# A change to a kernel

A Trainium2 kernel in raw Bass. Each change is traced through the code before it is run; then its result is given, and at the end why.

## The inputs

From the reference program:

~~~python
kernel_name = 'mk_macaron_d4_jaxref_r8_6fdff7'
~~~

The reference program's inputs, by name, type and shape:

~~~text
L0_attn_inputs: float32 [16, 256, 128]
L0_attn_key_param_tokens: float32 [512, 128]
L0_attn_value_param_tokens: float32 [512, 128]
L0_ffn_router_w: float32 [8, 128]
L0_ffn_w1: float32 [8, 256, 128]
L0_ffn_b1: float32 [8, 256]
L0_ffn_w2: float32 [8, 128, 256]
L0_ffn_b2: float32 [8, 128]
L1_attn_Wq: float32 [128, 128]
L1_attn_bq: float32 [128]
L1_attn_Wk: float32 [128, 128]
L1_attn_bk: float32 [128]
L1_attn_Wv: float32 [128, 128]
L1_attn_bv: float32 [128]
L1_attn_Wo: float32 [128, 128]
L1_attn_bo: float32 [128]
L1_ffn_Wr: float32 [128, 2]
L1_ffn_br: float32 [2]
L1_ffn_Wg: float32 [128, 8]
L1_ffn_bg: float32 [8]
L1_ffn_W1: float32 [8, 128, 512]
L1_ffn_b1: float32 [8, 512]
L1_ffn_W2: float32 [8, 512, 128]
L1_ffn_b2: float32 [8, 128]
L1_ffn_D1: float32 [128, 512]
L1_ffn_d1b: float32 [512]
L1_ffn_D2: float32 [512, 128]
L1_ffn_d2b: float32 [128]
L2_attn_Wq: float32 [128, 128]
L2_attn_Wk: float32 [128, 128]
L2_attn_Wv: float32 [128, 128]
L2_attn_Wo: float32 [128, 128]
L2_ffn_router_weight: float32 [16, 128]
L2_ffn_router_bias: float32 [16]
L2_ffn_w_gate: float32 [16, 64, 128]
L2_ffn_w_up: float32 [16, 64, 128]
L2_ffn_w_down: float32 [16, 128, 64]
L3_attn_Wq: float32 [128, 128]
L3_attn_Wk: float32 [128, 128]
L3_attn_Wv: float32 [128, 128]
L3_ffn_W1: float32 [512, 128]
L3_ffn_b1: float32 [512]
L3_ffn_W2: float32 [128, 512]
L3_ffn_b2: float32 [128]
~~~

## The kernel

This version passes the check below. Parts that the changes do not touch are left out, as marked.

~~~python
from contextlib import ExitStack
import numpy as np
import concourse.bass as bass
from concourse import mybir
F32 = mybir.dt.float32
F32R = mybir.dt.float32r
U32 = mybir.dt.uint32
BF16 = mybir.dt.bfloat16
ALU = mybir.AluOpType
ACT = mybir.ActivationFunctionType
AX = mybir.AxisListType
P = 128
D = 128
B, T = 16, 256
TOK = B * T
CH = 512
NT = CH // P
NC = TOK // CH
# ... lines 19 to 29 left out
GLU = dict(kind="glu", name="glu", n=8, ne=8, act=ACT.Silu, route="grouped", coef=0.5)
# ... lines 31 to 34 left out
def columns(parts):
    at, out = 0, {}
    for name, width in parts:
        out[name] = (at, width)
        at += width
    return out, at
# ... lines 41 to 43 left out
WB_COLS, WB_N = columns([("w1", 36 * D), ("w2", 36 * D)])
WA_COLS, WA_N = columns([("gate", 8 * D), ("up", 8 * D), ("down", 8 * D), ("router2", D), ("sel2", 8 * D),
                         ("wq2", D), ("wk2", D), ("wv2", D), ("wo2", D),
                         ("wq3", D), ("wk3", D), ("wv3", D), ("pad", D)])
W3_N = 8 * D
B_PIECE = WB_N // (3 * NC)
A_PIECE = WA_N // NC
assert B_PIECE * 3 * NC == WB_N and A_PIECE * NC == WA_N
C_COLS, C_N = columns([("ident", P), ("iota", 16), ("bias2", 16), ("b1_0", 16), ("b2_0", 8),
# ... lines 53 to 66 stand in the diff
        def sb(name, shape, dt=F32):
            return ctx.enter_context(nc.sbuf_tensor(name, shape, dt))
        def sem(name):
            return ctx.enter_context(nc.semaphore(name))
        x = sb("x", [P, TOK])
        z_hi, z_lo = sb("z_hi", [P, 2, CH], F32R), sb("z_lo", [P, 2, CH], F32R)
# ... lines 73 to 89 left out
        h_hi, h_lo = sb("h_hi", [P, 3, CH], F32R), sb("h_lo", [P, 3, CH], F32R)
        gain = sb("gain", [P, 2, CH])
        scaled = sb("scaled", [P, 2, CH])
        yT = sb("yT", [P, CH])
        z_tok = sb("z_tok", [P, NT, D])
        stats = sb("stats", [P, NT, 6])
# ... lines 96 to 110 left out
        cs = sb("cs", [P, NT, 32])
# ... lines 112 to 117 left out
        cT = sb("cT", [32, 2, CH], F32R)
# ... lines 119 to 132 left out
        bank = [ctx.enter_context(nc.psum_tensor(f"bank{i}", [P, CH], F32)) for i in range(8)]
        h_bank = [bank[0], bank[1], bank[4]]
        y_bank = [bank[2], bank[3]]
        gain_bank = bank[5]
# ... lines 137 to 147 left out
        z_done, zT_done, zhi_done, zlo_done = sem("z_done"), sem("zT_done"), sem("zhi_done"), sem("zlo_done")
        logits_done, lgT_done, back_done = sem("logits_done"), sem("lgT_done"), sem("back_done")
        route_step, exp_done, csT_done, cT_done = sem("route_step"), sem("exp_done"), sem("csT_done"), sem("cT_done")
        up_done, act_done = sem("up_done"), sem("act_done")
        hi_by_act, hi_by_dve, lo_done = sem("hi_by_act"), sem("hi_by_dve"), sem("lo_done")
        gain_mm, gain_done = sem("gain_mm"), sem("gain_done")
        y_done, scaled_done = sem("y_done"), sem("scaled_done")
        added = sem("added")
        yT_done, turned, x_done = sem("yT_done"), sem("turned"), sem("x_done")
# ... lines 157 to 163 left out
        glu_mm, silu_done, glu_uv, glu_h, glu_hi, glu_lo, glu_y = [sem(n) for n in (
# ... lines 165 to 171 left out
        def wait(eng, s, value):
            if isinstance(value, int) and value <= 0:
                return
            eng.wait_ge(s, value)
# ... lines 176 to 182 left out
        PAIRS = [before(L, lambda y: y["n"] if y["kind"] == "glu" else 0) for L in range(NL + 1)]
        GLUS = [before(L, lambda y: 1 if y["kind"] == "glu" else 0) for L in range(NL + 1)]
        PATS = [before(L, lambda y: 1 if y["kind"] == "pattention" else 0) for L in range(NL + 1)]
# ... lines 186 to 188 left out
        class Job:
            def __init__(self, L, c, u, pair=0):
                self.L, self.c, self.u, self.pair, self.y = L, c, u, pair, layers[L]
                self.J = L * NC + c
                self.R = ROUTED[L] + c
                n, ne = self.y["n"], self.y["ne"]
                self.tiles = TILES[L] + c * n
                self.half_tiles = TILES[L] // 2 + c * (n // 2)
                self.experts = EXPERTS[L] + c * ne
                self.gains = GAINS[L] + c * ne
                self.adds = ADDS[L] + c * (ne - 1)
                self.rsteps = RSTEPS[L] + c * R_STEPS.get(self.y["route"], 0)
        def job_first(job):
            return isinstance(job.c, int) and job.c == 0
# ... lines 203 to 211 stand in the diff
            return job.tiles
        def behind(job, prev, k, lag):
            if k >= lag:
                return job, k - lag
            if joined(job):
                return prev, prev.y["n"] + k - lag
            return None, 0
        def tail(job, after, lag):
            return 0 if after is not None and joined(after) else lag
        YT = [before(L, lambda y: 0 if y["kind"] == "ffn" and y["route"] else 1) for L in range(NL + 1)]
        def each_job(eng, main):
            for L in range(NL):
                def pair(c0, number):
                    for u in range(2):
                        c = c0 + u
                        job = Job(L, c, u, number)
                        if u == 1:
                            prev = Job(L, c0, 0)
                        elif isinstance(c0, int) and c0 == 0:
                            prev = Job(L - 1, NC - 1, 1) if L else None
                        else:
                            prev = Job(L, c0 - 1, 1)
                        if prev is not None and prev.y["kind"] == "retention":
                            prev = None
                        if isinstance(c, int) and c == NC - 1:
                            after = Job(L + 1, 0, 0) if L + 1 < NL else None
                        else:
                            after = Job(L, c + 1, 1 - u)
                        main(job, prev, after)
                pair(0, 0)
                with eng.Fori(1, NC // 2 - 1) as i:
                    pair(i * 2, i)
                pair(NC - 2, NC // 2 - 1)
        def hook_names(after):
            names = list(HOOKS) if after is not None else ["fin"]
            return names if after is None or after.y["route"] else names[:5]
# ... lines 248 to 251 left out
            return out
        def attention_hooks(job, after):
            groups = SEQ * job.y["heads"] // job.y["per"]
            names = hook_names(after)
            return spread(names[:5], groups), names[5:]
# ... lines 257 to 264 stand in the diff
            return out
        def weights(job, part, k):
            name = job.y["name"]
            if name == "ff0":
                a = W0_COLS[f"{part}_{k // 2}"][0] + (k % 2) * P
                return w0_hi[:, a:a + P], w0_lo[:, a:a + P]
            if name == "ff3":
                a = (0 if part == "w1" else 512) + k * P
                return w3_hi[:, a:a + P], w3_lo[:, a:a + P]
            if name == "ff1":
                a = WB_COLS[part][0] + k * P
                return wb_hi[:, a:a + P], wb_lo[:, a:a + P]
            raise ValueError(name)
# ... lines 278 to 296 left out
        def _(sp):
# ... lines 298 to 303 left out
            for i, (src, at, n) in enumerate(FIRST):
                if i >= 2:
                    sp.wait_ge(first_piece_split, i - 1)
                sp.dma_start(stage[:, i % 2, 0:n], {"ws": ws, "w0": w0}[src][:, at:at + n]).then_inc(first_piece_in[i % 2], 16)
# ... lines 308 to 329 left out
        def _(pool):
# ... lines 331 to 338 left out
            def rstd_of(job):
                pool.wait_ge(mean_done, job.J + 1)
                nc.gpsimd.tensor_tensor(var_eps[:, :], mean_var[:, :, 1], eps[:, :], ALU.add).then_inc(eps_added, 1)
                pool.wait_ge(eps_added, job.J + 1)
                wait(pool, z_done, job.J)
                nc.gpsimd.tensor_tensor(rstd[:, :], var_eps[:, :], minus_half[:, :], ALU.pow).then_inc(rstd_done, 1)
            def split_piece(number, slot, of_slot, hi, lo, n):
                w = stage[:, slot, 0:n]
                pool.wait_ge(piece_in[slot], of_slot * 16)
# ... lines 348 to 350 left out
            def weights_ahead(job):
                if job.L < 3 and NL > 3:
                    at = bass.ds(job.J * B_PIECE, B_PIECE)
                    split_piece(job.J, job.u, (job.L * NC // 2) + job.pair + 1, wb_hi[:, at], wb_lo[:, at], B_PIECE)
                if job.L == 5 and NL > 6:
                    at = bass.ds(job.c * A_PIECE, A_PIECE)
                    split_piece(job.c + 3 * NC, job.u, (3 * NC // 2) + job.pair + 1, wa_hi[:, at], wa_lo[:, at], A_PIECE)
            def add_expert(job, e):
# ... lines 359 to 369 stand in the diff
                    per = y["n"] // y["ne"]
                    hooks = hooks_at(job, after, TILE_AT)
                    for k in range(y["n"] + tail(job, after, 3)):
                        of, tile = behind(job, prev, k, 3)
                        if y["route"] and of is not None and tile % per == per - 1 and tile >= per:
                            add_expert(of, tile // per)
                        if k < y["n"] and "stats" in hooks[k]:
# ... lines 377 to 379 left out
                elif y["kind"] == "pattention":
                    pool.wait_ge(pa_squares, (PATS[job.L] + job.c) * NT + NT)
                    nc.gpsimd.tensor_tensor(norm[:, :], norm[:, :], per_key[:, :], ALU.mult).then_inc(pa_mean, 1)
                    pool.wait_ge(pa_mean, PATS[job.L] + job.c + 1)
                    nc.gpsimd.tensor_tensor(norm[:, :], norm[:, :], minus_half[:, :], ALU.pow).then_inc(pa_norm, 1)
                    if after is not None:
                        rstd_of(after)
                    weights_ahead(job)
                elif y["kind"] == "attention":
                    keys_of_heads(job, after)
                elif y["kind"] == "retention":
# ... lines 391 to 401 stand in the diff
            def keys_of_heads(job, after):
                y = job.y
                groups = SEQ * y["heads"] // y["per"]
                hooks, late_hooks = attention_hooks(job, after)
                G = GROUPS[job.L] + job.c * groups
# ... lines 407 to 409 left out
                for g in range(groups):
                    if y["heads"] > 1:
# ... lines 412 to 417 left out
                        nc.gpsimd.tensor_tensor(gain[:, g % 2, :].rearrange("p (h t) -> p h t", h=2), pool_k, hm,
                                                ALU.mult).then_inc(at_keys, 1)
# ... lines 420 to 424 left out
        def _(act):
            def hook(h, after):
                if h == "zsplit":
                    act.wait_ge(zT_done, after.J + 1)
                    nc.scalar.activation(z_hi[:, after.u, :], turn_bank[:, :], ACT.Copy).then_inc(zhi_done, 1)
                elif h == "logitsT":
                    act.wait_ge(logits_done, after.R + 1)
                    bias = {"ff0": "rb0", "ff1": "rb1", "glu": "rb2"}[after.y["name"]]
                    nc.scalar.activation(lgT[0:32, :], route_bank[0:32, :], ACT.Identity,
                                         bias=const(bias, 32)).then_inc(lgT_done, 1)
                elif h == "rx":
                    route = after.y["route"]
                    w = R_WIDTH[route]
                    act.wait_ge(route_step, after.rsteps + R_BEFORE_EXP[route])
                    src = lg if route == "grouped" else masked
                    nc.scalar.activation(ex[:, :, 0:w], src[:, :, 0:w],
                                         ACT.Sigmoid if route == "grouped" else ACT.Exp).then_inc(exp_done, 1)
                elif h == "cT":
                    act.wait_ge(csT_done, after.R + 1)
                    nc.scalar.activation(cT[:, after.u, :], route_bank[0:32, :], ACT.Copy).then_inc(cT_done, 1)
            def tile(job, k):
# ... lines 446 to 448 left out
                m = slot(job, k)
                bias = const({"ff0": "b1_0", "ff1": "b1_1", "ff3": "b1_3"}[y["name"]], P, k, k + 1)
                nc.scalar.activation(hidden[:, m, :], h_bank[m][:, :], y["act"], bias=bias).then_inc(act_done, 1)
                if k % 2 == 0:
                    act.wait_ge(act_done, job.tiles + k + 1)
# ... lines 454 to 461 stand in the diff
                    per = y["n"] // y["ne"]
                    hooks = hooks_at(job, after, TILE_AT)
                    for k in range(y["n"] + tail(job, after, 2)):
                        if k < y["n"]:
                            tile(job, k)
                        of, at = behind(job, prev, k, 2)
                        if y["route"] and of is not None and at % per == 0:
                            gain_of(of, at // per)
                        if k < y["n"]:
                            for h in hooks[k]:
                                hook(h, after)
                elif y["kind"] == "pattention":
                    n0 = PATS[job.L] + job.c
                    hooks = spread(hook_names(after), 6)
                    for h in hooks[0]:
                        hook(h, after)
                    for t in range(NT):
                        act.wait_ge(pa_logits, n0 * NT + t + 1)
                        if t == 0:
                            wait(act, pa_norm, n0)
                            wait(act, pa_turned, n0 * NT)
                            wait(act, pa_gelu, n0 * NT)
# ... lines 484 to 487 left out
                    act.wait_ge(pa_norm, n0 + 1)
                    for t in range(NT):
                        nc.scalar.activation(pat_rows(t), bank[t][:, :], ACT.Gelu, scale=norm[:, t:t + 1]).then_inc(pa_gelu, 1)
                    for k in range(4):
                        act.wait_ge(pa_turned, n0 * NT + k + 1)
                        nc.scalar.activation(h_hi[:, k % 3, :], bank[4 + k % 2][:, :], ACT.Copy).then_inc(pa_hi, 1)
# ... lines 494 to 502 left out
                elif y["kind"] == "retention":
                    if job_first(job):
                        act.wait_ge(yT_done, YT[job.L])
                    act.wait_ge(rt_proj, job.c * 3 + 1)
                    wait(act, rt_kv, job.c)
                    nc.scalar.activation(gain[:, 0, :], bank[0][:, :], ACT.Copy).then_inc(rt_keys, 1)
                    act.wait_ge(rt_proj, job.c * 3 + 2)
                    nc.scalar.activation(h_hi[:, 0, :], bank[1][:, :], ACT.Copy).then_inc(rt_vhi, 1)
                    act.wait_ge(rt_proj, job.c * 3 + 3)
                    nc.scalar.activation(queries[:, bass.ds(job.c * CH, CH)], bank[2][:, :], ACT.Copy).then_inc(rt_queries, 1)
                    for h in hook_names(after):
                        hook(h, after)
                elif y["kind"] == "glu":
                    n0 = PAIRS[job.L] + job.c * y["n"]
# ... lines 517 to 536 stand in the diff
            def attention(job, after):
                y = job.y
                heads, per = y["heads"], y["per"]
                groups = SEQ * heads // per
                A = ATTS[job.L] + job.c
                G = GROUPS[job.L] + job.c * groups
                hooks, late_hooks = attention_hooks(job, after)
# ... lines 544 to 546 left out
                for i, name in enumerate(("bq", "bk")):
# ... lines 548 to 550 left out
                    if heads > 1:
                        nc.scalar.activation(scaled[:, i, :], bank[i][:, :], ACT.Identity, bias=const(name)).then_inc(at_qk, 1)
                    else:
                        nc.scalar.activation(scaled[:, i, :], bank[i][:, :], ACT.Copy).then_inc(at_qk, 1)
                def turned_out(g):
                    act.wait_ge(at_turned, G + g + 1)
                    wait(act, at_pv, G + g - 1)
                    nc.scalar.activation(turned_p[:, g % 2, 0:2 * per * P], bank[4][:, 0:2 * per * P], ACT.Copy).then_inc(at_out_a, 1)
                for g in range(groups):
# ... lines 560 to 565 left out
                    for qb in range(2):
                        for h in range(per):
                            keys = (qb + 1) * P
                            at = h * P if qb == 0 else per * P + h * 2 * P
# ... lines 570 to 580 left out
                wait(act, turned, job.J)
                nc.scalar.activation(yT[:, :], bank[7][:, :], ACT.Copy).then_inc(at_raw, 1)
                act.wait_ge(at_back, A + 1)
                nc.scalar.activation(h_hi[:, 0, :], bank[5][:, :], ACT.Copy).then_inc(at_hi, 1)
# ... lines 585 to 592 left out
        def _(dve):
            routing = []
            def hook(h, prev, after):
                if h == "fin" and prev is not None:
                    dve.wait_ge(turned, prev.J + 1)
                    at = bass.ds(prev.c * CH, CH)
                    nc.vector.scalar_tensor_tensor(out=x[:, at], in0=turn_bank[:, :], scalar=prev.y["coef"],
                                                   in1=x[:, at], op0=ALU.mult, op1=ALU.add).then_inc(x_done, 1)
                elif h == "stats":
                    if after.L:
                        wait(dve, x_done, after.J - NC + 1)
                    elif isinstance(after.c, int) and after.c == 0:
                        dve.wait_ge(first_in, 16)
                    else:
                        dve.wait_ge(rest_in, 16)
                    wait(dve, mean_done, after.J)
                    for t in range(NT):
                        ins = nc.vector.bn_stats(stats[:, t, :], x[:, bass.ds(after.c * CH + t * D, D)])
                    ins.then_inc(stats_done, 1)
                    dve.wait_ge(stats_done, after.J + 1)
                    wait(dve, z_done, after.J)
                    carry_wait()
                    for t in range(NT):
                        ins = nc.vector.bn_aggr(mean_var[:, t, :], stats[:, t, :])
                    ins.then_inc(mean_done, 1)
                elif h == "z":
                    dve.wait_ge(rstd_done, after.J + 1)
                    wait(dve, zT_done, after.J)
                    for t in range(NT):
                        ins = nc.vector.tensor_scalar(z_tok[:, t, :], x[:, bass.ds(after.c * CH + t * D, D)],
                                                      mean_var[:, t, 0:1], rstd[:, t:t + 1], ALU.subtract, ALU.mult)
                    ins.then_inc(z_done, 1)
                elif h == "zsplit":
                    dve.wait_ge(zhi_done, after.J + 1)
                    nc.vector.tensor_tensor(z_lo[:, after.u, :], turn_bank[:, :], z_hi[:, after.u, :].bitcast(F32),
                                            ALU.subtract).then_inc(zlo_done, 1)
                elif h == "r1":
                    route_first(after)
                elif h == "r2a":
                    routing.append(route_second(after))
                    next(routing[-1])
                elif h in ("r2b", "r2c"):
                    next(routing[-1])
                elif h == "r2d":
                    assert next(routing[-1], None) is None
# ... lines 638 to 676 left out
            def route_second(job):
# ... lines 678 to 732 left out
                wait(dve, csT_done, job.R)
                nc.vector.tensor_copy(cs[:, :, 0:16], cs_r[:, :, :].bitcast(F32))
                step(nc.vector.tensor_tensor(cs[:, :, 16:32], cw[:, :, :], cs_r[:, :, :].bitcast(F32), ALU.subtract))
                assert count[0] == R_STEPS[kind], (kind, count[0])
            def tile(job, k):
                m = slot(job, k)
                if k % 2 == 0:
                    dve.wait_ge(hi_by_act, job.half_tiles + k // 2 + 1)
                else:
                    dve.wait_ge(act_done, job.tiles + k + 1)
                    nc.vector.tensor_copy(h_hi[:, m, :], hidden[:, m, :]).then_inc(hi_by_dve, 1)
                    dve.wait_ge(hi_by_dve, job.half_tiles + k // 2 + 1)
                nc.vector.tensor_tensor(h_lo[:, m, :], hidden[:, m, :], h_hi[:, m, :].bitcast(F32),
                                        ALU.subtract).then_inc(lo_done, 1)
            def scale_expert(job, e):
                y = job.y
                dve.wait_ge(y_done, job.experts + e + 1)
# ... lines 750 to 764 stand in the diff
                    per = y["n"] // y["ne"]
                    hooks = hooks_at(job, after, TILE_AT)
                    for k in range(y["n"] + tail(job, after, 3)):
                        if k < y["n"]:
                            tile(job, k)
                        of, at = behind(job, prev, k, 3)
                        if of is not None and at % per == per - 1:
                            scale_expert(of, at // per)
                        if k < y["n"]:
                            for h in hooks[k]:
                                hook(h, prev, after)
                elif y["kind"] == "pattention":
                    n0 = PATS[job.L] + job.c
                    hooks = spread(hook_names(after), 6)
# ... lines 779 to 781 left out
                    for k in range(4):
                        dve.wait_ge(pa_hi, n0 * NT + k + 1)
                        nc.vector.tensor_tensor(h_lo[:, k % 3, :], bank[4 + k % 2][:, :], h_hi[:, k % 3, :].bitcast(F32),
                                                ALU.subtract).then_inc(pa_lo, 1)
                        for h in hooks[2 + k]:
                            hook(h, prev, after)
                    dve.wait_ge(pa_y, n0 + 1)
                    wait(dve, turned, job.J)
                    nc.vector.tensor_copy(yT[:, :], bank[0][:, :]).then_inc(yT_done, 1)
                elif y["kind"] == "attention":
# ... lines 792 to 794 left out
                elif y["kind"] == "retention":
                    retention(job, prev, after)
                elif y["kind"] == "glu":
                    n0 = PAIRS[job.L] + job.c * y["n"]
                    hooks = hooks_at(job, after)
                    for k in range(y["n"]):
# ... lines 801 to 816 stand in the diff
                                        ALU.subtract).then_inc(glu_lo, 1)
            def ternary_weights():
                count = [0]
                def step(ins):
                    count[0] += 1
# ... lines 822 to 824 left out
                step(nc.vector.tensor_scalar(w_size[:, 2:4], bank[7][:, 0:2], 1.0 / (4 * D * D), 1e-8, ALU.mult, ALU.max))
                nc.vector.tensor_scalar(w_size[:, 4:6], w_size[:, 2:4], 0.5, None, ALU.mult)
                step(nc.vector.tensor_scalar(w_size[:, 6:8], w_size[:, 2:4], -0.5, None, ALU.mult))
                for m in range(2):
# ... lines 829 to 831 left out
                    at = slice(512 * m, 512 * (m + 1))
# ... lines 833 to 840 left out
            def retention(job, prev, after):
# ... lines 842 to 846 left out
                nc.vector.tensor_tensor(h_lo[:, 0, :], bank[1][:, :], h_hi[:, 0, :].bitcast(F32), ALU.subtract).then_inc(rt_vlo, 1)
# ... lines 848 to 850 left out
                nc.vector.tensor_tensor(scaled[:, 0, :], bank[3][:, :], gain[:, 0, :], ALU.mult).then_inc(rt_kv, 1)
                dve.wait_ge(rt_kv, c + 1)
                for b in range(SEQ):
                    nc.vector.tensor_tensor(moments[:, 0, :], moments[:, 0, :], scaled[:, 0, b * T:(b + 1) * T],
                                            ALU.add).then_inc(rt_moment, 1)
# ... lines 856 to 860 left out
            def retention_end(job):
                nc.vector.tensor_tensor_scan(states[:, 1:T], decay[:, 1:T], moments[:, 0, 1:T], 0.0,
                                             ALU.mult, ALU.add).then_inc(rt_scan, 1)
# ... lines 864 to 869 left out
                with dve.Fori(0, NC) as c:
                    J = job.L * NC + c
                    at = bass.ds(c * CH, CH)
                    dve.wait_ge(turned, J)
                    nc.vector.tensor_tensor(yT[:, :].rearrange("p (b t) -> p b t", b=SEQ),
                                            queries[:, at].rearrange("p (b t) -> p b t", b=SEQ),
                                            states_t[:, :].rearrange("p (o t) -> p o t", o=1).broadcast_to([P, SEQ, T]),
                                            ALU.mult).then_inc(yT_done, 1)
                    dve.wait_ge(turned, J + 1)
                    nc.vector.tensor_tensor(x[:, at], turn_bank[:, :], x[:, at], ALU.add).then_inc(x_done, 1)
            def attention(job, prev, after):
# ... lines 881 to 885 left out
                hooks, late_hooks = attention_hooks(job, after)
                scale = float(D // heads) ** -0.5
                values, turned_p = attention_buffers(job)
# ... lines 889 to 953 left out
            for i, (src, at, n) in enumerate(FIRST):
                hi, lo = {"ws": (ws_hi, ws_lo), "w0": (w0_hi, w0_lo)}[src]
                dve.wait_ge(first_piece_in[i % 2], 16 * (i // 2 + 1))
                nc.vector.tensor_copy(hi[:, at:at + n], stage[:, i % 2, 0:n]).then_inc(first_piece_hi, 1)
# ... lines 958 to 964 left out
            last = Job(NL - 1, NC - 1, 1)
            hook("fin", last, None)
        @block.tensor
        def _(pe):
            def product(out, w, z, start, stop):
                (w_hi, w_lo), (a_hi, a_lo) = w, z
                nc.tensor.matmul(out, w_hi, a_hi, start=start, stop=False)
                nc.tensor.matmul(out, w_hi, a_lo, start=False, stop=False)
                return nc.tensor.matmul(out, w_lo, a_hi, start=False, stop=stop)
            def hook(h, prev, after):
                if h == "fin" and prev is not None:
                    if prev.y["kind"] == "ffn" and prev.y["route"]:
                        pe.wait_ge(added, prev.adds + prev.y["ne"] - 1)
                    else:
                        pe.wait_ge(yT_done, YT[prev.L] + prev.c + 1)
                    pe.wait_ge(zlo_done, prev.J + (3 if after is not None else 1 if job_is_last(prev) else 2))
                    for t in range(NT):
                        ins = nc.tensor.transpose(turn_bank[:, t * P:(t + 1) * P], yT[:, t * P:(t + 1) * P], ident)
                    ins.then_inc(turned, 1)
                elif h == "zT":
                    pe.wait_ge(z_done, after.J + 1)
                    if after.y["kind"] == "retention" and not job_first(after):
                        pe.wait_ge(x_done, after.L * NC - (isinstance(after.c, int) and after.c == 1))
                    else:
                        wait(pe, x_done, after.J - 2)
                    for t in range(NT):
                        ins = nc.tensor.transpose(turn_bank[:, t * P:(t + 1) * P], z_tok[:, t, :], ident)
                    ins.then_inc(zT_done, 1)
                elif h == "logits":
                    pe.wait_ge(zlo_done, after.J + 1)
                    wait(pe, cT_done, after.R)
                    product(route_bank[:, :], router(after), z_of(after), True, True).then_inc(logits_done, 1)
                elif h == "back":
                    pe.wait_ge(const_ready, 1)
                    pe.wait_ge(lgT_done, after.R + 1)
                    for t in range(NT):
                        ins = nc.tensor.transpose(route_bank[:, t * P:(t + 1) * P], lgT[:, t * P:(t + 1) * P], ident)
                    ins.then_inc(back_done, 1)
                elif h == "cs":
                    pe.wait_ge(route_step, after.rsteps + R_STEPS[after.y["route"]])
                    for t in range(NT):
                        ins = nc.tensor.transpose(route_bank[0:32, t * P:(t + 1) * P], cs[:, t, :], ident)
                    ins.then_inc(csT_done, 1)
            def z_of(job):
                return z_hi[:, job.u, :], z_lo[:, job.u, :]
            def up(job, k):
                first_piece(job, k)
                wait(pe, act_done, tile_before(job, k))
                product(h_bank[slot(job, k)][:, :], weights(job, "w1", k), z_of(job), True, True).then_inc(up_done, 1)
# ... lines 1014 to 1016 left out
            def gain_bc(job, e):
                wait(pe, gain_done, job.gains + e)
                nc.tensor.matmul(gain_bank[:, :], sel1[:, e, :], cT[:, job.u, :], start=True, stop=True).then_inc(gain_mm, 1)
            def down(job, k):
                per = job.y["n"] // job.y["ne"]
                e = k // per
# ... lines 1023 to 1032 stand in the diff
            def main(job, prev, after):
                y = job.y
                pe.wait_ge(zlo_done, job.J + 1)
                if y["kind"] == "ffn":
                    per = y["n"] // y["ne"]
                    hooks = hooks_at(job, after, PE_AT)
                    if y["route"]:
                        pe.wait_ge(cT_done, job.R + 1)
                    if job.L and layers[job.L - 1]["kind"] != "ffn":
                        quiet(job)
                    if y["name"] == "ff3" and job_first(job):
                        pe.wait_ge(ternary_step, TERNARY_STEPS)
                    if not joined(job):
                        for k in range(3):
                            up(job, k)
                    for k in range(y["n"]):
# ... lines 1049 to 1053 left out
                        elif after is not None and joined(after):
                            if k == y["n"] - 3:
                                pe.wait_ge(zlo_done, after.J + 1)
# ... lines 1057 to 1063 left out
                elif y["kind"] == "attention":
                    if y["heads"] == 1 and isinstance(job.c, int) and job.c == 0:
                        pe.wait_ge(ternary_sum, 2)
                        wait(pe, cT_done, ROUTED[job.L])
# ... lines 1068 to 1073 left out
            def retention(job, prev, after):
# ... lines 1075 to 1078 left out
                product(bank[0][:, :], late("wk3"), z_of(job), True, True).then_inc(rt_proj, 1)
                product(bank[1][:, :], late("wv3"), z_of(job), True, True).then_inc(rt_proj, 1)
                product(bank[2][:, :], late("wq3"), z_of(job), True, True).then_inc(rt_proj, 1)
                pe.wait_ge(rt_vlo, c + 1)
                nc.tensor.matmul(bank[3][:, :], ones_r[:, :], h_hi[:, 0, :], start=True, stop=False)
                nc.tensor.matmul(bank[3][:, :], ones_r[:, :], h_lo[:, 0, :], start=False, stop=True).then_inc(rt_vsum, 1)
                if isinstance(c, int) and c == NC - 1:
# ... lines 1086 to 1089 left out
                    pe.wait_ge(zlo_done, job.J + 1)
                    with pe.Fori(0, NC) as i:
                        pe.wait_ge(yT_done, i + (YT[job.L] + 1))
# ... lines 1093 to 1095 left out
                        ins.then_inc(turned, 1)
                for h in hook_names(after):
                    hook(h, prev, after)
            def quiet(job):
                if isinstance(job.c, int) and job.c == 0:
                    before_ = layers[job.L - 1]
                    if before_["kind"] == "ffn" and before_["route"]:
                        pe.wait_ge(scaled_done, GAINS[job.L])
                        pe.wait_ge(added, ADDS[job.L])
                    else:
                        wait(pe, yT_done, YT[job.L])
            def z_tile(job, t):
                return z_hi[:, job.u, t * P:(t + 1) * P], z_lo[:, job.u, t * P:(t + 1) * P]
            def pattention(job, prev, after):
                n0 = PATS[job.L] + job.c
                hooks = spread(hook_names(after), 6)
# ... lines 1112 to 1114 left out
                wait(pe, yT_done, YT[job.L] + job.c)
                for t in range(NT):
                    product(bank[t][:, :], z_tile(job, t), small("key"), True, True).then_inc(pa_logits, 1)
# ... lines 1118 to 1120 left out
                for k in range(4):
                    pe.wait_ge(pa_gelu, n0 * NT + NT)
                    if k >= 2:
                        pe.wait_ge(pa_lo, n0 * NT + k - 1)
                    elif k < 2:
                        wait(pe, pa_lo, n0 * NT)
# ... lines 1127 to 1129 left out
                    if k >= 1:
                        pat_down(n0, k - 1)
                    for h in hooks[2 + k]:
                        hook(h, prev, after)
                pat_down(n0, 3)
            def pat_down(n0, k):
                pe.wait_ge(pa_lo, n0 * NT + k + 1)
                ins = product(bank[0][:, :], small("value", k * P, (k + 1) * P), (h_hi[:, k % 3, :], h_lo[:, k % 3, :]), k == 0, k == 3)
                if k == 3:
                    ins.then_inc(pa_y, 1)
            def glu(job, prev, after):
                n = job.y["n"]
                n0 = PAIRS[job.L] + job.c * n
# ... lines 1143 to 1171 stand in the diff
                groups = SEQ * heads // per
                A = ATTS[job.L] + job.c
                G = GROUPS[job.L] + job.c * groups
                hooks, late_hooks = attention_hooks(job, after)
                values, turned_p = attention_buffers(job)
                quiet(job)
                wait(pe, yT_done, YT[job.L] + job.c)
                w = small if heads > 1 else late
                n = "1" if heads > 1 else "2"
                product(bank[0][:, :], w("wq" + n), z_of(job), True, True).then_inc(at_proj, 1)
                product(bank[1][:, :], w("wk" + n), z_of(job), True, True).then_inc(at_proj, 1)
                for t in range(NT):
                    ins = product(bank[2][:, t * P:(t + 1) * P], z_tile(job, t), w("wv" + n), True, True)
# ... lines 1185 to 1206 left out
                def turn(g):
                    pe.wait_ge(at_probs, G + g + 1)
                    wait(pe, at_out_a, G + g)
                    wait(pe, at_out_d, G + g)
                    probs = hidden[:, :, :].rearrange("p a n -> p (a n)").rearrange("p (s n) -> p s n", s=2)[:, g % 2, :]
                    for h in range(per):
                        nc.tensor.transpose(bank[4][:, 2 * h * P:(2 * h + 1) * P], probs[:, h * P:(h + 1) * P], ident)
                        at = per * P + h * 2 * P
                        nc.tensor.transpose(bank[4][:, (2 * h + 1) * P:(2 * h + 2) * P], probs[:, at:at + P], ident)
                        ins = nc.tensor.transpose(bank[5][:, h * P:(h + 1) * P], probs[:, at + P:at + 2 * P], ident)
                    ins.then_inc(at_turned, 1)
                def weigh(g):
                    b, hp = g // (groups // SEQ), g % (groups // SEQ)
                    pe.wait_ge(at_out_a, G + g + 1)
                    pe.wait_ge(at_out_d, G + g + 1)
                    for h in range(per):
                        at = (hp * per + h) * D
                        head = hp * per + h
                        nc.tensor.matmul(bank[7][:, b * T:(b + 1) * T], values[:, 2 * b, at:at + D],
                                         turned_p[:, g % 2, 2 * h * P:(2 * h + 2) * P],
                                         start=head == 0, stop=False, skip_group_check=True)
                        ins = nc.tensor.matmul(bank[7][:, b * T + P:(b + 1) * T], values[:, 2 * b + 1, at:at + D],
                                               turned_p[:, g % 2, (2 * per + h) * P:(2 * per + h + 1) * P],
                                               start=False, stop=head == heads - 1, skip_group_check=True)
                    ins.then_inc(at_pv, 1)
                pe.wait_ge(at_v, A + 1)
                wait(pe, cT_done, job_routed(job))
# ... lines 1234 to 1276 left out
def lay_out(i):
# ... lines 1278 to 1280 left out
    w1, w2 = i["L0_ffn_w1"], i["L0_ffn_w2"]
# ... lines 1282 to 1329 left out
~~~

## The check

Each version is built for the chip and then run in the instruction-level simulator with its race detector on. The run must end, and the outputs must be finite and agree with the reference within bounds. A version can fail by a data race, a semaphore race, a deadlock, NaN or inf, wrong values, a read of memory that it has not written, or a refusal by the build. The simulator fills memory that was never written with NaN and refuses most reads of bytes that still belong to an earlier tile.

## Change 1, to the kernel above

~~~diff
--- before.py
+++ after.py
@@ -53,14 +53,17 @@
                        ("b1_1", 36), ("b2_1", 9), ("b1_3", 4), ("b2_3", 1), ("rb0", 1), ("rb1", 1), ("rb2", 1),
                        ("bq", 1), ("bk", 1), ("bo", 1), ("bv", D), ("hmask", HEADS), ("cmask", P)])
 HOOKS = ["stats", "z", "zT", "zsplit", "fin", "logits", "logitsT", "back", "r1", "rx", "r2a", "r2b", "r2c", "r2d", "cs", "cT"]
-PE_AT = {"zT": 1, "logits": 3, "fin": 4, "back": 5, "cs": 12}
-TILE_AT = {"stats": 0, "z": 1, "zsplit": 4, "logitsT": 6, "fin": 7, "r1": 8, "rx": 9,
-           "r2a": 10, "r2b": 11, "r2c": 12, "r2d": 13, "cT": 15}
+PE_AT = {"zT": 2, "logits": 4, "fin": 5, "back": 6, "cs": 13}
+TILE_AT = {"stats": 0, "z": 2, "zsplit": 5, "logitsT": 7, "fin": 8, "r1": 9, "rx": 10,
+           "r2a": 11, "r2b": 12, "r2c": 13, "r2d": 14, "cT": 15}
 R_STEPS = {"softmax": 13, "softmax_dense": 14, "grouped": 23}
 TERNARY_STEPS = 14
 R_BEFORE_EXP = {"softmax": 3, "softmax_dense": 3, "grouped": 1}
 R_WIDTH = {"softmax": 8, "softmax_dense": 10, "grouped": 16}
 FIRST = [("ws", 0, 256)] + [("w0", i * 512, 512) for i in range(8)] + [("ws", 256 + i * 512, 512) for i in range(3)]
+GLU_AT = {"stats": 0, "z": 1, "zT": 1, "zsplit": 2, "logits": 2, "fin": 3, "logitsT": 3, "back": 3, "r1": 4, "rx": 4,
+          "r2a": 4, "r2b": 5, "r2c": 5, "r2d": 6, "cs": 6, "cT": 6}
+assert all(k < GLU["n"] - 1 for k in GLU_AT.values())
 def twelve_sublayers(nc, x_in, w0, ws, wb, wa, w3, cst, sel, x_out, layers=LAYERS):
     NL = len(layers)
     with ExitStack() as ctx:
@@ -203,9 +206,11 @@
         def job_is_last(job):
             return job.L == NL - 1 and isinstance(job.c, int) and job.c == NC - 1
         def joined(job):
-            return job.y["kind"] == "ffn" and bool(job.y["route"]) and not job_first(job)
+            return bool(job.y["route"]) and not job_first(job)
         def slot(job, k):
             return (k + (job.u if job.y["n"] % 3 else 0)) % 3
+        def turn(job, e):
+            return (e + (job.u if job.y["ne"] % 2 else 0)) % 2
         def tile_before(job, k):
             if k >= 3 or joined(job) and (job.y["n"] % 3 == 0 or job.u == 1):
                 return job.tiles + k - 2
@@ -257,8 +262,12 @@
         def hooks_at(job, after, places=None):
             names = hook_names(after)
             n = job.y["n"]
-            if job.y["route"] and job.y["kind"] == "ffn":
-                return [[h for h in names if places.get(h) == k] for k in range(n)]
+            if job.y["kind"] == "glu":
+                return [[h for h in names if GLU_AT[h] == k] for k in range(n)]
+            if job.y["route"]:
+                last = {"cs": n - 3, "cT": n - 1}
+                at = {h: max(places[h], min(last[h], places[h] + 3)) if h in last else places[h] for h in places}
+                return [[h for h in names if at.get(h) == k] for k in range(n)]
             out = [[] for _ in range(n)]
             for i, h in enumerate(names):
                 out[min(n - 1, 1 + i * (n - 1) // len(names))].append(h)
@@ -359,11 +368,11 @@
                 pool.wait_ge(scaled_done, job.gains + e + 1)
                 if e == 1:
                     wait(pool, turned, job.J)
-                    a = scaled[:, 0, :]
+                    a = scaled[:, turn(job, 0), :]
                 else:
                     pool.wait_ge(added, job.adds + e - 1)
                     a = yT[:, :]
-                nc.gpsimd.tensor_tensor(yT[:, :], a, scaled[:, e % 2, :], ALU.add).then_inc(added, 1)
+                nc.gpsimd.tensor_tensor(yT[:, :], a, scaled[:, turn(job, e), :], ALU.add).then_inc(added, 1)
             def main(job, prev, after):
                 y = job.y
                 if y["kind"] == "ffn":
@@ -391,11 +400,12 @@
                     if after is not None:
                         rstd_of(after)
                 elif y["kind"] == "glu":
+                    n0 = PAIRS[job.L] + job.c * y["n"]
                     hooks = hooks_at(job, after)
                     for k in range(y["n"]):
-                        pool.wait_ge(glu_uv, PAIRS[job.L] + job.c * y["n"] + k + 1)
+                        pool.wait_ge(glu_uv, n0 + k + 1)
                         pool.wait_ge(gain_done, job.gains + k + 1)
-                        wait(pool, glu_lo, PAIRS[job.L] + job.c * y["n"] + (k - 2 if k >= 3 else 0))
+                        wait(pool, glu_lo, n0 + (k - 2 if k >= 3 else (-1, 0, -2)[k]))
                         nc.gpsimd.tensor_tensor(hidden[:, k % 3, :], scaled[:, k % 2, :], gain[:, k % 2, :], ALU.mult).then_inc(glu_h, 1)
                         if k >= 1 and "stats" in hooks[k - 1]:
                             rstd_of(after)
@@ -454,8 +464,8 @@
                     nc.scalar.activation(h_hi[:, m, :], hidden[:, m, :], ACT.Copy).then_inc(hi_by_act, 1)
             def gain_of(job, e):
                 act.wait_ge(gain_mm, job.gains + e + 1)
-                wait(act, scaled_done, job.gains + (e - 1 if e >= 2 else 0))
-                nc.scalar.activation(gain[:, e % 2, :], gain_bank[:, :], ACT.Copy).then_inc(gain_done, 1)
+                wait(act, scaled_done, job.gains + e - 1)
+                nc.scalar.activation(gain[:, turn(job, e), :], gain_bank[:, :], ACT.Copy).then_inc(gain_done, 1)
             def main(job, prev, after):
                 y = job.y
                 if y["kind"] == "ffn":
@@ -517,20 +527,18 @@
                     hooks = hooks_at(job, after)
                     for k in range(y["n"]):
                         act.wait_ge(glu_mm, n0 + k + 1)
-                        if k < 2:
-                            wait(act, glu_h, n0)
-                        else:
-                            act.wait_ge(glu_h, n0 + k - 1)
+                        wait(act, glu_h, n0 + k - 1)
                         nc.scalar.activation(scaled[:, k % 2, :], glu_bank(0, k)[:, :], ACT.Silu).then_inc(silu_done, 1)
                         act.wait_ge(gain_mm, job.gains + k + 1)
                         nc.scalar.activation(gain[:, k % 2, :], gain_bank[:, :], ACT.Copy).then_inc(gain_done, 1)
-                        if k >= 1:
+                        if k == 0 and joined(job):
+                            glu_split(n0 - y["n"], y["n"] - 1)
+                        elif k >= 1:
                             glu_split(n0, k - 1)
                             for h in hooks[k - 1]:
                                 hook(h, after)
-                    glu_split(n0, y["n"] - 1)
-                    for h in hooks[-1]:
-                        hook(h, after)
+                    if tail(job, after, 1):
+                        glu_split(n0, y["n"] - 1)
             def glu_split(n0, k):
                 act.wait_ge(glu_h, n0 + k + 1)
                 nc.scalar.activation(h_hi[:, k % 3, :], hidden[:, k % 3, :], ACT.Copy).then_inc(glu_hi, 1)
@@ -750,15 +758,13 @@
                 b2 = const({"ff0": "b2_0", "ff1": "b2_1", "ff3": "b2_3"}[y["name"]], P, e, e + 1)
                 if y["route"]:
                     dve.wait_ge(gain_done, job.gains + e + 1)
-                    if e >= 2:
-                        wait(dve, added, job.adds + e - 2 + (e == 2))
-                    else:
-                        wait(dve, added, job.adds)
-                    nc.vector.scalar_tensor_tensor(out=scaled[:, e % 2, :], in0=y_bank[e % 2][:, :], scalar=b2,
-                                                   in1=gain[:, e % 2, :], op0=ALU.add, op1=ALU.mult).then_inc(scaled_done, 1)
+                    wait(dve, added, job.adds + (e - 1 if e < 2 else max(e - 2, 1)))
+                    m = turn(job, e)
+                    nc.vector.scalar_tensor_tensor(out=scaled[:, m, :], in0=y_bank[m][:, :], scalar=b2,
+                                                   in1=gain[:, m, :], op0=ALU.add, op1=ALU.mult).then_inc(scaled_done, 1)
                 else:
                     wait(dve, turned, job.J)
-                    nc.vector.tensor_scalar(yT[:, :], y_bank[e % 2][:, :], b2, None, ALU.add).then_inc(yT_done, 1)
+                    nc.vector.tensor_scalar(yT[:, :], y_bank[turn(job, e)][:, :], b2, None, ALU.add).then_inc(yT_done, 1)
             def main(job, prev, after):
                 y = job.y
                 if y["kind"] == "ffn":
@@ -801,16 +807,21 @@
                         dve.wait_ge(silu_done, n0 + k + 1)
                         nc.vector.tensor_tensor(scaled[:, k % 2, :], scaled[:, k % 2, :], glu_bank(1, k)[:, :],
                                                 ALU.mult).then_inc(glu_uv, 1)
+                        if k == 0 and joined(job):
+                            glu_split(n0 - y["n"], y["n"] - 1)
+                        if k == 1 and joined(job):
+                            glu_out(prev)
                         if k >= 1:
                             glu_split(n0, k - 1)
                             for h in hooks[k - 1]:
                                 hook(h, prev, after)
-                    glu_split(n0, y["n"] - 1)
-                    for h in hooks[-1]:
-                        hook(h, prev, after)
-                    dve.wait_ge(glu_y, GLUS[job.L] + job.c + 1)
-                    wait(dve, turned, job.J)
-                    nc.vector.tensor_copy(yT[:, :], bank[4][:, :]).then_inc(yT_done, 1)
+                    if tail(job, after, 1):
+                        glu_split(n0, y["n"] - 1)
+                        glu_out(job)
+            def glu_out(job):
+                dve.wait_ge(glu_y, GLUS[job.L] + job.c + 1)
+                wait(dve, turned, job.J)
+                nc.vector.tensor_copy(yT[:, :], bank[4][:, :]).then_inc(yT_done, 1)
             def glu_split(n0, k):
                 dve.wait_ge(glu_hi, n0 + k + 1)
                 nc.vector.tensor_tensor(h_lo[:, k % 3, :], hidden[:, k % 3, :], h_hi[:, k % 3, :].bitcast(F32),
@@ -1023,10 +1034,10 @@
                 pe.wait_ge(lo_done, job.tiles + k + 1)
                 if k % per == 0:
                     if job.y["route"]:
-                        wait(pe, scaled_done, job.gains + (e - 1 if e >= 2 else 0))
+                        wait(pe, scaled_done, job.gains + e - 1)
                     else:
                         wait(pe, yT_done, YT[job.L] + job.c)
-                ins = product(y_bank[e % 2][:, :], weights(job, "w2", k), (h_hi[:, slot(job, k), :], h_lo[:, slot(job, k), :]),
+                ins = product(y_bank[turn(job, e)][:, :], weights(job, "w2", k), (h_hi[:, slot(job, k), :], h_lo[:, slot(job, k), :]),
                               k % per == 0, k % per == per - 1)
                 if k % per == per - 1:
                     ins.then_inc(y_done, 1)
@@ -1143,29 +1154,39 @@
                 hooks = hooks_at(job, after)
                 quiet(job)
                 pe.wait_ge(cT_done, job.R + 1)
-                def pair(k):
-                    if k >= 2:
-                        pe.wait_ge(glu_uv, n0 + k - 1)
-                    else:
-                        wait(pe, glu_uv, n0)
+                def pair(job, k):
+                    wait(pe, glu_uv, PAIRS[job.L] + job.c * n + k - 1)
                     product(glu_bank(0, k)[:, :], late("gate", k * P, (k + 1) * P), z_of(job), True, True)
                     product(glu_bank(1, k)[:, :], late("up", k * P, (k + 1) * P), z_of(job), True, True).then_inc(glu_mm, 1)
+                def weigh(job, k):
                     wait(pe, gain_done, job.gains + k)
                     sel = late("sel2", k * P, (k + 1) * P)[0]
                     nc.tensor.matmul(gain_bank[:, :], sel[0:32, :], cT[:, job.u, :], start=True, stop=True).then_inc(gain_mm, 1)
-                pair(0)
-                pair(1)
+                if not joined(job):
+                    pair(job, 0)
+                    weigh(job, 0)
+                    pair(job, 1)
+                weigh(job, 1)
                 for k in range(n):
+                    if k + 2 < n:
+                        pair(job, k + 2)
+                        weigh(job, k + 2)
                     pe.wait_ge(glu_lo, n0 + k + 1)
                     if k == 0:
                         wait(pe, yT_done, YT[job.L] + job.c)
                     ins = product(bank[4][:, :], late("down", k * P, (k + 1) * P), (h_hi[:, k % 3, :], h_lo[:, k % 3, :]), k == 0, k == n - 1)
                     if k == n - 1:
                         ins.then_inc(glu_y, 1)
-                    if k + 2 < n:
-                        pair(k + 2)
                     for h in hooks[k]:
                         hook(h, prev, after)
+                    if k + 2 >= n and after is not None and joined(after):
+                        if k + 2 == n:
+                            pe.wait_ge(zlo_done, after.J + 1)
+                            pair(after, 0)
+                        else:
+                            pe.wait_ge(cT_done, after.R + 1)
+                            weigh(after, 0)
+                            pair(after, 1)
             def attention(job, prev, after):
                 y = job.y
                 heads, per = y["heads"], y["per"]
~~~

### Trace

1. Hunks in order.
   - PE_AT and TILE_AT shift by one for several hooks; GLU_AT is new.
   - `joined` now includes the glu kind (its `route="grouped"`); new `turn(job, e)` picks scaled, gain and y_bank slots by parity of `u` when `ne` is odd.
   - `hooks_at` places glu hooks from GLU_AT, and moves ffn "cs"/"cT" up to 3 later.
   - Pool `add_expert` uses `turn`; the pool glu wait on `glu_lo` takes (-1, 0, -2) at k<3.
   - Act `gain_of` waits `scaled_done >= gains+e-1`; the act glu loop carries the last split into the next job.
   - DVE `scale_expert` has new `added` waits; the DVE glu loop carries the last split and `glu_out`.
   - PE `down` waits less and uses `turn`; PE `glu` prefetches `pair(after,0)`, `weigh(after,0)`, `pair(after,1)`.

2. Name check. In PE `attention` there is a nested `def turn(g)`. It is local to `attention`, and `down` is a sibling function, so `down` resolves `turn` to the outer one. A local `weigh` in `glu` likewise does not meet attention's `weigh`. Act's `turned_out` is a different name. `tail` and `behind` use `joined`, and glu's `n=8` is present. `tail(job, after, 1)` returns 0 if the next job is joined.

3. Who else calls `joined`? `tile_before` and `behind` serve ffn only. `main` of the PE ffn tests `after is not None and joined(after)`. For the last ffn job of a layer, `after.c` is 0, so `joined` is false even when the next layer is glu. Within a layer, `after` has the same kind. `job.y["route"]` must exist for every kind; `hook_names` already reads `after.y["route"]` for any kind, so the key exists. `job.y["ne"]` is read by Job for all kinds.

4. `turn` on ne. For glu, ne=8 is even, so `turn` equals e%2. For an ffn with odd ne (b2_1 has 9 columns and b1_1 has 36 tiles, so ff1 has ne=9), turn is (e+u)%2. ff3 has ne=1: turn is (0+u)%2, so the banks alternate. Every ffn use of the buffers (scaled, gain, y_bank) appears to use `turn` in pool, act, DVE and PE.

5. ff1 chain from prev (u=0, ne=9) to job (u=1). The last expert e=8 of prev uses slot 0. Job's e=0 uses slot (0+1)%2=1, e=1 slot 0. Slots therefore alternate across the boundary. PE `down` e=0 waits `scaled_done >= gains-1`: experts up to prev e=7, the last user of slot 1, are finished. e=1 waits `gains`, so prev e=8 is read. For ff0 with ne=4 (b2_0 has 8 columns, so ne=8) the slots alternate as well. At layer changes `quiet` applies when `job.L and layers[job.L - 1]["kind"] != "ffn"`. Suppose ff1 follows ff0 or the reverse: NC=8, so the last job has u=1. If ff1 (u=1) ends at e=8, its slot is (8+1)%2=1, and the following layer with u=0 starts at slot 0. That alternates too.

6. `gain_of` act: gain slot for e overwritten once `scaled_done >= gains+e-1`, meaning gain number gains+e-2 has been consumed. With alternation this is the same slot's last reader. What of the glu, where act writes gain[:, k%2] under no `scaled_done`? In glu, ACT's `glu_h` wait covers the Pool product that last read that slot. GAINS adds `ne` per job of a routed layer; `quiet` waits `scaled_done >= GAINS[job.L]` only on a prior routed ffn. If glu does not increment scaled_done, a later routed ffn would deadlock; but the earlier code's `scaled_done >= job.gains + e - 1` at e>=2 and pool's `scaled_done >= job.gains + e + 1` have the same dependence, and `ADDS`/`GAINS` come from left-out lines. The old wait at e=0,1 was `gains`, so the new one asks for no more.

7. `scale_expert` `added` waits. e=0 waits `adds-1`; e=1 waits `adds`; e=2 waits adds+1; e=3 waits adds+1; e=4 adds+2. Adds are ne-1 per job: add number adds+1 is e=1 (reads slots 0 and 1 of the job), adds+e is expert e. Expert e overwrites the slot of e-2, whose add is adds+e-2, or adds+1 for e-2=0 and also for e=3 (e-2=1). That matches. At e=0 the slot belongs to prev expert ne-2, added by add number adds-1; correct. At e=1 it is prev's ne-1, added at adds; correct. The first job with L=0 has adds=0, waits of -1 skip. With runtime c the value is an expression, starting from c>=2, so positive.

8. yT in `add_expert` e=1: `wait(pool, turned, job.J)`. Pool e=1 writes yT from prev's fin; unchanged. PE fin waits `added >= prev.adds + ne - 1`.

9. Ffn hooks moved. `fin` on PE is at k=5, DVE `fin` at k=8; pool's add of prev's last expert sits at `behind` lag 3. DVE job k=0..2 finishes prev's experts: k=2 gives prev tile n-1. Then pool at k=2 adds it. PE at k=5 then transposes into turn_bank. The same bank receives zT at PE k=2. Order on PE: zT(k=2), then fin(k=5), with `zlo_done >= prev.J + 3` = after.J+1, since after.J is prev.J+2. zsplit on DVE is at k=5, act's at k=5. Does fin at PE k=5 block anything needed by DVE k=5? PE at hooks k=5 has issued downs through about k=5 and ups to k+3 or so; DVE tile k=5 needs up(5) through act; up(5) is issued by PE by then. DVE `behind` lag 3 at k=5 needs y_done of tile 2. Closes.

10. DVE "z" at k=2 and "stats" at k=0. Pool `rstd_of(after)` is called at "stats" in hooks[k], after `behind` at k=0. At k=0 the pool step adds prev tile n-3 if its tile%per==per-1. At stats, the DVE order is tile, scale, hook, so mean_done follows; pool computes rstd; DVE z at k=2 waits rstd_done. PE zT at k=2 waits z_done. The DVE `fin` for prev's x, hook k=8, and `stats` of after: for after.L equal, `x_done >= after.J - NC + 1` refers to the earlier layer. At a layer crossing, after=(L+1,0) needs x_done L*NC+1, long past. PE zT waits `x_done >= after.J-2`= prev.J, so DVE finished reading turn_bank of the job before prev; prev's `fin` follows later. Closes.

11. PE logits k=4 before fin at k=5: logits wait zlo_done after.J+1, which needs DVE k=5, which needs up(5), act tile 5 and act k=5 hook zsplit. At PE hook k=4, is up(5) issued? The deciding lines 1049-1053 are left out, but `if k == y["n"] - 3: pe.wait_ge(zlo_done, after.J + 1)` next to `elif after is not None and joined(after)` points to up(k+3) before the hooks, so up(7) is out. Does up(7) itself stall? It needs act_done of tile 4 (tiles+5), fine. DVE tile 5 needs h slot: act's hidden slot waits (left out) on earlier lo_done and maybe y/down. h_hi slot 5%3=2 needs down(2) done; issued. Also DVE scale at k=5 of tile 2: down(2). Act gain_of at k=5, lag 2, tile 3: gain_mm from PE; where gain_bc is issued is in left-out down lines. Old distances were hook k=3 with zsplit k=4; new k=4 with k=5. The relation is uniformly shifted by one, so the tile alignment is kept apart from parity to per.

12. Parity: ff1 per=4, ff0 n=8 or 16. If ff0 has n=16 (b1_0 16), per=2, and max position TILE cT=15=n-1; "cs" at max(13, min(13,16))=13. For n=16: cs PE 13, cT 15. For n=36: cs 16, cT 18. Does r2d at DVE 14 precede cs at PE 13 without a cycle? PE at hook 13 waits route_step of DVE k=14. DVE k=14 tile needs up(14), issued by PE k=11. DVE scale at k=14 is lag 3, tile 11: down(11) issued. Act gain_of at k=14 covers tile 12 when 12%2==0, expert 6: gain_mm 7, which PE issues with down(12), k=12, or earlier. At hook 13, down(13) precedes (if the loop is up, down, hooks). Then DVE reaches 14. Act cT at 15 needs csT_done; act tile 15 needs up(15) issued at k=12. Old cs 12 with r2d 13 was the same relation. At k=13=n-3, PE also waits `zlo_done >= after.J+1`, ahead of up(after,0). Then at joined, `pe.wait_ge(cT_done, job.R+1)` at the next main follows csT on act k=15: act gain_of at 15 lag 2 tile 13 odd, none. Closes.

13. Are gain_bc parity effects different at odd places? "r2a" at 11 waits on exp at act rx k=10; back at PE 6 needs lgT act 7: act k=7 needs up(7), issued at PE k=4; act gain_of at 7 lag 2, tile 5, odd none; old act 6 had tile 4, expert 2. fin on DVE at 8 waits turned from PE 5. r1 at DVE 9 precedes rx at act 10. Fine.

14. route_bank: which bank is it, and does it share with glu banks? Banks 0,1,4 h, 2,3 y, 5 gain; turn_bank and route_bank are on left-out lines, probably 6 and 7. In glu, glu_bank(0/1,k) uses banks 0..3 presumably; bank 4 accumulates.

15. Glu PE in detail. First job c=0, not joined: pair0, weigh0, pair1, weigh1. k=0: pair2 waits glu_uv n0+1, weigh2 waits gain_done gains+2; act's gain_done 2 happens in its k=1, after glu_mm n0+2, `glu_h >= n0`. Fine. Then down(0) waits glu_lo n0+1: act glu_split(k=0) occurs in act k=1 after gain 1; it needs glu_h n0+1. Pool k=0 waits glu_uv n0+1, gain_done 1. DVE split 0 at its k=1. Then PE k=1: pair3 waits glu_uv n0+2, weigh3 needs gain_done gains+3: act k=2, waiting glu_h n0+1 and glu_mm n0+3. Issued. Good.

16. Hooks on PE at k=1: zT waits z_done: DVE "z" hook in hooks[1], run at DVE k=2 after split(1). DVE k=2 needs silu 3, from glu_mm 3, issued. Pool rstd_of at k=1 since hooks[0] has stats. DVE stats run at DVE k=1. Good. PE zT at k=1 issued after pair3, down1. logits k=2 waits zlo_done: zsplit in hooks[2], run at DVE/act k=3; needs pair3, issued, and act k=3's `glu_h n0+2`, gain_mm 4 (weigh3 issued). Split 2 needs glu_h 3. Good. PE k=3: pair5; down3 needs split 3 at act/DVE k=4, needing pair4, issued at PE k=2. But DVE k=3 hooks[2] zsplit then k=4 split 3 then hooks[3] fin: waits turned from PE k=3 fin. PE fin requires zlo_done prev.J+3 = after.J+1, done, and yT_done of prev (`added` if prev is a routed ffn). Then back at PE k=3 waits lgT: act hooks[3] logitsT at act k=4. act needs logits_done at PE k=2. Good. r1 DVE hooks[4] at k=5 waits back; needs pair5, issued at PE k=3. rx act at k=5, waits route_step from DVE k=5. r2a DVE k=5 hooks[4] waits exp_done; r1 comes before r2a in HOOKS order. Good. r2b, r2c hooks[5] DVE k=6; r2d hooks[6] DVE k=7. PE cs k=6 waits route_step all: DVE k=7 needs pair7, issued at PE k=5. Act k=7 with gain 7: weigh7. Good. cT at act hooks[6], k=7, after csT.

17. PE tail, k=6: after hooks, `zlo_done after.J+1`, pair(after,0): waits glu_uv next n0' + (-1) = n0+7. DVE k=6 done. glu_bank(·,0) parity 0 last used by pair6, uv number 7. Correct. k=7: down7 needs glu_lo n0+8. Split 7 is done by act at the next job's k=0: act k=0 waits `glu_mm >= n0'+1` — pair(after,0), issued at PE k=6. It then waits `gain_mm >= gains'+1`, before its split: `act.wait_ge(gain_mm, job.gains + k + 1)` precedes `glu_split(n0 - y["n"], y["n"] - 1)`. That increment is `weigh(after, 0)`, which PE issues at `k + 2 >= n` with `k + 2 != n`, that is at k=7, after `pe.wait_ge(glu_lo, n0 + k + 1)` with k=7. Question: is there a cycle? PE k=7: waits glu_lo n0+8. glu_lo n0+8 needs DVE split 7, which needs glu_hi n0+8 from act's next k=0, after act's wait for gain_mm gains'+1. gain_mm gains'+1 comes from weigh(after,0), behind PE's glu_lo wait.

18. Check the branch indices: n=8. k=6: k+2=8>=8 and equal, so `zlo_done` and `pair(after, 0)`. k=7: k+2=9, the else: `cT_done`, `weigh(after, 0)`, `pair(after, 1)`. In that iteration `pe.wait_ge(glu_lo, n0 + k + 1)` comes first, and `k + 2 < n` is false. So weigh(after,0) is indeed after the glu_lo wait.

19. Is the split 7 otherwise run? `if tail(job, after, 1)` with after joined gives 0, so act and DVE skip it within job c=0. Act's next main begins k=0: glu_mm met, glu_h n0'-1=n0+7 met by pool k=6, Silu, then gain_mm. gain_mm has counted gains+8 = gains' so far; it needs gains'+1. Nobody else printed increments gain_mm for this: `gain_bc` is the ffn's. PE is in order for matmuls and its waits block. So the wait is closed: PE awaits DVE, DVE awaits act, act awaits PE. No other engine splits: act's only glu_split calls are the printed three.

20. Recheck act lines: `act.wait_ge(gain_mm, job.gains + k + 1)`, the gain copy, then `if k == 0 and joined(job): glu_split(...)`. These are context lines, and the order holds. job.gains = GAINS[L]+c*8, so gains' = gains+8 and counts match weigh 0..7 of job c=0. The old code ran `glu_split(n0, 7)` at the job's end, before any wait on the next gain. The cycle is new.

21. Remaining, briefly. Pool at joined k=0 waits glu_lo n0'-1 = n0+7, which is met; it then waits gain_done gains'+1, also blocked. h slot 7%3=1 with next k=0 slot 0: no clash. ffn changes closed in steps 5 to 13.

22. Weighing: the ffn layers before appear sound, and the glu layer's first joined boundary (c=0 to c=1) blocks on every schedule. Forecast: the run stops with PE, act and DVE waiting on each other. No value or race fault is seen earlier on the printed lines.

Verdict before the run: it deadlocks (chance of passing: 4 in 100).

### Result

The version deadlocked.

~~~text
DeadlockException: Deadlock detected!
simulate(): machine quiescent with 15 timeline(s) still parked — deadlock:
  Core 0: PE waits for DVE, DVE waits for ACT, ACT waits for PE.
  The program has branches, so an instruction said to be still to come may never run.
  Core 0: PE is stuck at I-30491 (Matmult, kernel.py:982): glu_lo (Sem177) is 7 and must be >= 8. DVE I-16964 (TensorTensor, kernel.py:827) would add 1, but DVE is stuck at it; 88 more instructions would add to it.
  Core 0: DVE is stuck at I-16964 (TensorTensor, kernel.py:827): glu_hi (Sem176) is 7 and must be >= 8. ACT I-7917 (Activation, kernel.py:544) would add 1, but comes 1 instruction after I-7915, where ACT is stuck; 88 more instructions would add to 
~~~

## Trying a fix

Step 17 found this fault. PE's `glu_lo` at 7, needing 8, is its k=7 wait; DVE's `glu_hi` at 7 is the carried split. ACT, one instruction short of that split, is parked at the `gain_mm` wait that `weigh(after, 0)` must feed.

~~~diff
--- before.py
+++ after.py
@@ -530,9 +530,9 @@
                         wait(act, glu_h, n0 + k - 1)
                         nc.scalar.activation(scaled[:, k % 2, :], glu_bank(0, k)[:, :], ACT.Silu).then_inc(silu_done, 1)
+                        if k == 0 and joined(job):
+                            glu_split(n0 - y["n"], y["n"] - 1)
                         act.wait_ge(gain_mm, job.gains + k + 1)
                         nc.scalar.activation(gain[:, k % 2, :], gain_bank[:, :], ACT.Copy).then_inc(gain_done, 1)
-                        if k == 0 and joined(job):
-                            glu_split(n0 - y["n"], y["n"] - 1)
-                        elif k >= 1:
+                        if k >= 1:
                             glu_split(n0, k - 1)
                             for h in hooks[k - 1]:
~~~

The carried split now needs only `glu_mm` from `pair(after, 0)`, issued before PE's last `glu_lo` wait, and Pool's eighth `glu_h`. DVE can then finish `h_lo`, and PE reaches `weigh(after, 0)`. That `glu_mm` follows `down` of tile 6, so tile 4's reads of `h_hi` slot 1 are over. Counts stay unchanged. The remaining risk is a fault in the later glu jobs or layers that the deadlock hid. Chance of passing: 86 in 100.

The patched version passed the check.

The run confirms that moving the deferred split cures the ring, and no hidden fault showed; the patched version was not run on a chip. The carried split stays, and every wait of the loop remains. At a joined job's first trip, ACT's gain copy now comes after the Pool product that the split needs. PE could instead issue `weigh(after, 0)` before its last `glu_lo` wait, which is untested.

## Why change 1 failed

The rule comes from the code: an engine meets its waits in program order, so a wait whose increment depends on a step placed behind it never ends. Before the change, each job ran its own last split, ahead of the next job's first `gain_mm` wait. The Trainium skill's page on debugging hangs lists unsatisfiable semaphore waits as a cause of hangs, so a chip would hang too (not run).

The trace in hindsight. The forecast was right. Steps 17 to 19 decided it and hold, and the run matches their counts.

Step 8 is false: "Pool e=1 writes yT from prev's fin". The code adds `scaled[:, turn(job, 0), :]` and `scaled[:, turn(job, e), :]`; `turned` only guards the overwrite.

Step 21 is false in order: "it then waits gain_done". Pool waits `glu_uv`, then `gain_done`, then `glu_lo`.

Step 20 is false in part: the `gain_mm` wait and the gain copy are context lines, but `if k == 0 and joined(job):` and its `glu_split` are lines the change adds. The order it states holds.

Steps 9 and 11 are false in a detail: with `per` 2 or 4, tile 2 ends no expert, so DVE scales nothing there, and tile 3 begins none, so ACT copies no gain there.

Step 5 writes "ne=4" and corrects it to 8 in the same sentence. Steps 6, 9, 11, 12 and 14 rest partly on left-out lines or guesses. The patched version keeps the `turn` slots and the moved hooks, which settles their doubts for the check only.

To carry over. When a loop's last step is deferred into the next job's first trip, check that every wait placed before it can be met by an increment that does not itself depend on that deferred step.
